# Cross-batch lookahead for the TensorE source matmuls in `phase_rows` and the GpSimd token copies in `phase_out`, with a peeled last trip

A Trainium2 kernel in raw Bass, reviewed for correctness before it was run.

## The reference

~~~python
import numpy as np
import jax
import jax.numpy as jnp
def _softmax(x, axis=-1):
    return jax.nn.softmax(x, axis=axis)
def _gelu(x):
    return jax.nn.gelu(x, approximate=True)
def _silu(x):
    return jax.nn.silu(x)
def _sigmoid(x):
    return jax.nn.sigmoid(x)
def _layernorm(x, axis=-1, eps=1e-05):
    m = jnp.mean(x, axis=axis, keepdims=True)
    v = jnp.var(x, axis=axis, keepdims=True)
    return (x - m) / jnp.sqrt(v + eps)
def _scatter_add(tgt, idx, src, axis=0):
    return tgt.at[idx].add(src)
def _segment_sum(src, seg, n):
    return jax.ops.segment_sum(src, seg, n)
kernel_name = 'mk_sandwich_d2_jaxref_r4_bbf901'
def setup_inputs(seed: int=0):
    np.random.seed(seed)
    _w = jnp.asarray
    def _L0_attn_setup():
        import jax, jax.numpy as jnp
        import numpy as np
        B, T, C = (4, 512, 256)
        def wkv(k, v, w, u, reverse):
            def step(carry, kv):
                num, den, mx = carry
                k_t, v_t = kv
                ku = k_t + u
                m = jnp.maximum(mx, ku)
                e1 = jnp.exp(mx - m)
                e2 = jnp.exp(ku - m)
                y = (e1 * num + e2 * v_t) / (e1 * den + e2)
                mw = mx + w
                mn = jnp.maximum(mw, k_t)
                e1s = jnp.exp(mw - mn)
                e2s = jnp.exp(k_t - mn)
                return ((e1s * num + e2s * v_t, e1s * den + e2s, mn), y)
            z = jnp.zeros_like(k[:, 0])
            init = (z, z, jnp.full_like(z, -1e+38))
            ks = jnp.swapaxes(k, 0, 1)
            vs = jnp.swapaxes(v, 0, 1)
            _, ys = jax.lax.scan(step, init, (ks, vs), reverse=reverse)
            return jnp.swapaxes(ys, 0, 1)
        key = jax.random.key(seed)
        k1, k2, k3, k4, k5, k6, k7 = jax.random.split(key, 7)
        x = jax.random.normal(k1, (B, T, C), dtype=jnp.float32)
        rkv_w = jax.random.normal(k2, (6 * C, C), dtype=jnp.float32) / np.sqrt(C)
        out_w = jax.random.normal(k3, (C, 2 * C), dtype=jnp.float32) / np.sqrt(2 * C)
        time_decay = jax.random.uniform(k4, (C,), jnp.float32, -6.0, -5.0)
        time_first = jax.random.uniform(k5, (C,), jnp.float32, -3.0, 0.0)
        time_decay_rev = jax.random.uniform(k6, (C,), jnp.float32, -6.0, -5.0)
        time_first_rev = jax.random.uniform(k7, (C,), jnp.float32, -3.0, 0.0)
        return {'x': x, 'rkv_w': rkv_w, 'out_w': out_w, 'time_decay': time_decay, 'time_first': time_first, 'time_decay_rev': time_decay_rev, 'time_first_rev': time_first_rev}
    _L0_attn_in = _L0_attn_setup()
    def _L0_ffn_setup():
        import jax, jax.numpy as jnp
        import numpy as np
        B, S, D, E, H, K = (64, 512, 256, 32, 1024, 8)
        key = jax.random.key(seed)
        k0, k1, k2, k3 = jax.random.split(key, 4)
        x = jax.random.normal(k0, (B, S, D), jnp.float32)
        gate_w = jax.random.normal(k1, (E, D), jnp.float32) * (1.0 / np.sqrt(D))
        gate_b = jnp.zeros((E,), jnp.float32)
        w1 = jax.random.normal(k2, (E, D + 1, H), jnp.float32) * (1.0 / np.sqrt(D + 1))
        w2 = jax.random.normal(k3, (E, H + 1, D), jnp.float32) * (1.0 / np.sqrt(H + 1))
        return {'x': x, 'gate_w': gate_w, 'gate_b': gate_b, 'w1': w1, 'w2': w2}
    _L0_ffn_in = _L0_ffn_setup()
    def _L1_attn_setup():
        import jax, jax.numpy as jnp
        import numpy as np
        HIDDEN = 256
        N_HEAD = 16
        HEAD_DIM = HIDDEN // N_HEAD
        BATCH = 1
        SEQ = 1024
        THETA = 10000.0
        def _rope_cos_sin(seq_len, head_dim, dtype=jnp.float32):
            inv_freq = 1.0 / THETA ** (jnp.arange(0, head_dim, 2, dtype=dtype) / head_dim)
            t = jnp.arange(seq_len, dtype=dtype)
            freqs = jnp.outer(t, inv_freq)
            return (jnp.cos(freqs), jnp.sin(freqs))
        def _apply_rope(x, cos, sin):
            x2 = x.reshape(*x.shape[:-1], -1, 2)
            x_re, x_im = (x2[..., 0], x2[..., 1])
            c = cos[None, :, None, :]
            s = sin[None, :, None, :]
            out_re = x_re * c - x_im * s
            out_im = x_re * s + x_im * c
            out = jnp.stack([out_re, out_im], axis=-1)
            return out.reshape(x.shape)
        key = jax.random.key(seed)
        kx, kq, kk, kv = jax.random.split(key, 4)
        scale = 1.0 / np.sqrt(HIDDEN)
        return {'x': jax.random.normal(kx, (BATCH, SEQ, HIDDEN), dtype=jnp.float32), 'wq': jax.random.normal(kq, (HIDDEN, HIDDEN), dtype=jnp.float32) * scale, 'wk': jax.random.normal(kk, (HIDDEN, HIDDEN), dtype=jnp.float32) * scale, 'wv': jax.random.normal(kv, (HIDDEN, HIDDEN), dtype=jnp.float32) * scale}
    _L1_attn_in = _L1_attn_setup()
    def _L1_ffn_setup():
        import jax, jax.numpy as jnp
        import numpy as np
        B, T, D, E, H = (4, 512, 256, 4, 8)
        EPS = 1e-05
        def _uniform(k, shape, bound):
            return jax.random.uniform(k, shape, jnp.float32, -bound, bound)
        def _layernorm(x, w, b):
            mu = jnp.mean(x, axis=-1, keepdims=True)
            var = jnp.mean(jnp.square(x - mu), axis=-1, keepdims=True)
            return (x - mu) * jax.lax.rsqrt(var + EPS) * w + b
        key = jax.random.key(seed)
        ks = jax.random.split(key, 12)
        wb = np.sqrt(6.0 / D) / np.sqrt(6.0)
        wb = 1.0 / np.sqrt(D)
        return {'x': jax.random.normal(ks[0], (B, T, D), jnp.float32), 'router_prob': jax.random.uniform(ks[1], (B, T, E), jnp.float32), 'norm_w': jnp.ones((D,), jnp.float32), 'norm_b': jnp.zeros((D,), jnp.float32), 'q_w': _uniform(ks[2], (D, D), wb), 'q_b': _uniform(ks[3], (D,), wb), 'k_w': _uniform(ks[4], (D, D), wb), 'k_b': _uniform(ks[5], (D,), wb), 'v_w': _uniform(ks[6], (D, D), wb), 'v_b': _uniform(ks[7], (D,), wb), 'o_w': _uniform(ks[8], (D, D), wb), 'o_b': _uniform(ks[9], (D,), wb)}
    _L1_ffn_in = _L1_ffn_setup()
    _d = {'L0_attn_x': _L0_attn_in['x'], 'L0_attn_rkv_w': _L0_attn_in['rkv_w'], 'L0_attn_out_w': _L0_attn_in['out_w'], 'L0_attn_time_decay': _L0_attn_in['time_decay'], 'L0_attn_time_first': _L0_attn_in['time_first'], 'L0_attn_time_decay_rev': _L0_attn_in['time_decay_rev'], 'L0_attn_time_first_rev': _L0_attn_in['time_first_rev'], 'L0_ffn_gate_w': _L0_ffn_in['gate_w'], 'L0_ffn_gate_b': _L0_ffn_in['gate_b'], 'L0_ffn_w1': _L0_ffn_in['w1'], 'L0_ffn_w2': _L0_ffn_in['w2'], 'L1_attn_wq': _L1_attn_in['wq'], 'L1_attn_wk': _L1_attn_in['wk'], 'L1_attn_wv': _L1_attn_in['wv'], 'L1_ffn_router_prob': _L1_ffn_in['router_prob'], 'L1_ffn_norm_w': _L1_ffn_in['norm_w'], 'L1_ffn_norm_b': _L1_ffn_in['norm_b'], 'L1_ffn_q_w': _L1_ffn_in['q_w'], 'L1_ffn_q_b': _L1_ffn_in['q_b'], 'L1_ffn_k_w': _L1_ffn_in['k_w'], 'L1_ffn_k_b': _L1_ffn_in['k_b'], 'L1_ffn_v_w': _L1_ffn_in['v_w'], 'L1_ffn_v_b': _L1_ffn_in['v_b'], 'L1_ffn_o_w': _L1_ffn_in['o_w'], 'L1_ffn_o_b': _L1_ffn_in['o_b']}
    _x0 = _d['L0_attn_x']
    _d['L0_attn_x'] = jax.random.normal(jax.random.fold_in(jax.random.key(seed), 1), (4, 2048, 256), dtype=_x0.dtype)
    del _x0
    return _d
def reference(L0_attn_x, L0_attn_rkv_w, L0_attn_out_w, L0_attn_time_decay, L0_attn_time_first, L0_attn_time_decay_rev, L0_attn_time_first_rev, L0_ffn_gate_w, L0_ffn_gate_b, L0_ffn_w1, L0_ffn_w2, L1_attn_wq, L1_attn_wk, L1_attn_wv, L1_ffn_router_prob, L1_ffn_norm_w, L1_ffn_norm_b, L1_ffn_q_w, L1_ffn_q_b, L1_ffn_k_w, L1_ffn_k_b, L1_ffn_v_w, L1_ffn_v_b, L1_ffn_o_w, L1_ffn_o_b):
    def _L0_attn_ref(x, rkv_w, out_w, time_decay, time_first, time_decay_rev, time_first_rev):
        import jax, jax.numpy as jnp
        import numpy as np
        B, T, C = (4, 512, 256)
        def wkv(k, v, w, u, reverse):
            def step(carry, kv):
                num, den, mx = carry
                k_t, v_t = kv
                ku = k_t + u
                m = jnp.maximum(mx, ku)
                e1 = jnp.exp(mx - m)
                e2 = jnp.exp(ku - m)
                y = (e1 * num + e2 * v_t) / (e1 * den + e2)
                mw = mx + w
                mn = jnp.maximum(mw, k_t)
                e1s = jnp.exp(mw - mn)
                e2s = jnp.exp(k_t - mn)
                return ((e1s * num + e2s * v_t, e1s * den + e2s, mn), y)
            z = jnp.zeros_like(k[:, 0])
            init = (z, z, jnp.full_like(z, -1e+38))
            ks = jnp.swapaxes(k, 0, 1)
            vs = jnp.swapaxes(v, 0, 1)
            _, ys = jax.lax.scan(step, init, (ks, vs), reverse=reverse)
            return jnp.swapaxes(ys, 0, 1)
        b, t, c = x.shape
        rkv = jnp.einsum('btc,dc->btd', x, rkv_w).reshape(b, t, 2, 3, c)
        r_f, k_f, v_f = (rkv[:, :, 0, 0], rkv[:, :, 0, 1], rkv[:, :, 0, 2])
        r_b, k_b, v_b = (rkv[:, :, 1, 0], rkv[:, :, 1, 1], rkv[:, :, 1, 2])
        out_f = jax.nn.sigmoid(r_f) * wkv(k_f, v_f, -jnp.exp(time_decay), time_first, False)
        out_b = jax.nn.sigmoid(r_b) * wkv(k_b, v_b, -jnp.exp(time_decay_rev), time_first_rev, True)
        out_cat = jnp.concatenate([out_f, out_b], axis=-1)
        return jnp.einsum('btd,cd->btc', out_cat, out_w)
    def _L0_ffn_ref(x, gate_w, gate_b, w1, w2):
        import jax, jax.numpy as jnp
        import numpy as np
        B, S, D, E, H, K = (64, 512, 256, 32, 1024, 8)
        b, s, d = x.shape
        logits = jnp.einsum('bsd,ed->bse', x, gate_w) + gate_b
        probs = jax.nn.softmax(logits, axis=-2)
        vals_t, idx_t = jax.lax.top_k(probs.transpose(0, 2, 1), K)
        vals = vals_t.transpose(0, 2, 1)
        idx = idx_t.transpose(0, 2, 1)
        flat_idx = idx.reshape(b, K * E)
        tok = jnp.take_along_axis(x, flat_idx[:, :, None], axis=1)
        tok = tok.reshape(b, K, E, d)
        merged = jnp.einsum('bked,bke->bed', tok, vals)
        ones = jnp.ones(merged.shape[:-1] + (1,), merged.dtype)
        h = jnp.einsum('bei,eih->beh', jnp.concatenate([merged, ones], -1), w1)
        h = jax.nn.gelu(h, approximate=False)
        o = jnp.einsum('bej,ejo->beo', jnp.concatenate([h, ones], -1), w2)
        out_tok = jnp.einsum('beo,bke->bkeo', o, vals).reshape(b, K * E, d)
        out = jnp.zeros_like(x).at[jnp.arange(b)[:, None], flat_idx].add(out_tok)
        return out
    def _L1_attn_ref(x, wq, wk, wv):
        import jax, jax.numpy as jnp
        import numpy as np
        HIDDEN = 256
        N_HEAD = 16
        HEAD_DIM = HIDDEN // N_HEAD
        BATCH = 1
        SEQ = 1024
        THETA = 10000.0
        def _rope_cos_sin(seq_len, head_dim, dtype=jnp.float32):
            inv_freq = 1.0 / THETA ** (jnp.arange(0, head_dim, 2, dtype=dtype) / head_dim)
            t = jnp.arange(seq_len, dtype=dtype)
            freqs = jnp.outer(t, inv_freq)
            return (jnp.cos(freqs), jnp.sin(freqs))
        def _apply_rope(x, cos, sin):
            x2 = x.reshape(*x.shape[:-1], -1, 2)
            x_re, x_im = (x2[..., 0], x2[..., 1])
            c = cos[None, :, None, :]
            s = sin[None, :, None, :]
            out_re = x_re * c - x_im * s
            out_im = x_re * s + x_im * c
            out = jnp.stack([out_re, out_im], axis=-1)
            return out.reshape(x.shape)
        B, S, _ = x.shape
        xq = (x @ wq.T).reshape(B, S, N_HEAD, HEAD_DIM).astype(jnp.float32)
        xk = (x @ wk.T).reshape(B, S, N_HEAD, HEAD_DIM).astype(jnp.float32)
        xv = (x @ wv.T).reshape(B, S, N_HEAD, HEAD_DIM).astype(jnp.float32)
        cos, sin = _rope_cos_sin(S, HEAD_DIM)
        q = _apply_rope(xq, cos, sin)
        k = _apply_rope(xk, cos, sin)
        scores = jnp.einsum('bqhd,bkhd->bhqk', q, k) / jnp.sqrt(jnp.asarray(HEAD_DIM, dtype=q.dtype))
        attn = jax.nn.softmax(scores, axis=-1)
        out = jnp.einsum('bhqk,bkhd->bqhd', attn, xv)
        return out.reshape(B, S, N_HEAD * HEAD_DIM)
    def _L1_ffn_ref(x, router_prob, norm_w, norm_b, q_w, q_b, k_w, k_b, v_w, v_b, o_w, o_b):
        import jax, jax.numpy as jnp
        import numpy as np
        B, T, D, E, H = (4, 512, 256, 4, 8)
        EPS = 1e-05
        def _uniform(k, shape, bound):
            return jax.random.uniform(k, shape, jnp.float32, -bound, bound)
        def _layernorm(x, w, b):
            mu = jnp.mean(x, axis=-1, keepdims=True)
            var = jnp.mean(jnp.square(x - mu), axis=-1, keepdims=True)
            return (x - mu) * jax.lax.rsqrt(var + EPS) * w + b
        e_cnt = router_prob.shape[2]
        b, t, d = x.shape
        n = t // e_cnt
        h = H
        scale = d ** (-0.5)
        qs, ks_, vs = ([], [], [])
        for e in range(e_cnt):
            xe = x[:, e * n:(e + 1) * n, :]
            xn = _layernorm(xe, norm_w, norm_b)
            m = d // 2 ** e
            xm = xn[..., :m]
            qs.append(jnp.einsum('bnm,dm->bnd', xm, q_w[:, :m]) + q_b)
            ks_.append(jnp.einsum('bnm,dm->bnd', xm, k_w[:, :m]) + k_b)
            vs.append(jnp.einsum('bnm,dm->bnd', xm, v_w[:, :m]) + v_b)
        q = jnp.concatenate(qs, axis=1)
        k = jnp.concatenate(ks_, axis=1)
        v = jnp.concatenate(vs, axis=1)
        dh = d // h
        q = q.reshape(b, t, h, dh).transpose(0, 2, 1, 3)
        k = k.reshape(b, t, h, dh).transpose(0, 2, 1, 3)
        v = v.reshape(b, t, h, dh).transpose(0, 2, 1, 3)
        attn = jnp.einsum('bhqd,bhkd->bhqk', q, k) * scale
        attn = jax.nn.softmax(attn, axis=-1)
        attn_out = jnp.einsum('bhqk,bhkd->bhqd', attn, v)
        attn_out = attn_out.transpose(0, 2, 1, 3).reshape(b, t, d)
        outs = []
        for e in range(e_cnt):
            sl = slice(e * n, (e + 1) * n)
            m = d // 2 ** e
            xm = attn_out[:, sl, :m]
            out = jnp.einsum('bnm,om->bno', xm, o_w[:m, :m]) + o_b[:m]
            pad = d - m
            if pad:
                out = jnp.pad(out, ((0, 0), (0, 0), (0, pad)))
            outs.append(out + x[:, sl, :])
        return jnp.concatenate(outs, axis=1)
    x = L0_attn_x
    x = x + _layernorm(_L0_attn_ref(_layernorm(x, axis=-1), L0_attn_rkv_w, L0_attn_out_w, L0_attn_time_decay, L0_attn_time_first, L0_attn_time_decay_rev, L0_attn_time_first_rev), axis=-1)
    x = x + _layernorm(_L0_ffn_ref(_layernorm(x, axis=-1), L0_ffn_gate_w, L0_ffn_gate_b, L0_ffn_w1, L0_ffn_w2), axis=-1)
    x = x + _layernorm(_L1_attn_ref(_layernorm(x, axis=-1), L1_attn_wq, L1_attn_wk, L1_attn_wv), axis=-1)
    x = x + _layernorm(_L1_ffn_ref(_layernorm(x, axis=-1), L1_ffn_router_prob, L1_ffn_norm_w, L1_ffn_norm_b, L1_ffn_q_w, L1_ffn_q_b, L1_ffn_k_w, L1_ffn_k_b, L1_ffn_v_w, L1_ffn_v_b, L1_ffn_o_w, L1_ffn_o_b), axis=-1)
    return x
_drawn_inputs = setup_inputs
def setup_inputs(seed=0):
    import zlib
    import numpy as np
    out = dict(_drawn_inputs(seed))
    spreads = {'L0_ffn_gate_b': (0.0, 2.0), 'L1_ffn_norm_w': (1.0, 0.6), 'L1_ffn_norm_b': (0.0, 0.8)}
    factors = {'L0_attn_time_first': 48.098,
     'L0_attn_time_first_rev': 40.612,
     'L1_ffn_q_w': 8.0,
     'L1_ffn_q_b': 62.871,
     'L1_ffn_k_w': 8.0,
     'L1_ffn_k_b': 64.0,
     'L1_ffn_v_b': 8.0,
     'L1_ffn_o_b': 6.043}
    for name, (base, spread) in spreads.items():
        noise = np.random.default_rng([zlib.crc32(name.encode()), seed]).standard_normal(out[name].shape)
        drawn = base * np.exp(spread * noise) if base else spread * noise
        out[name] = jnp.asarray(drawn.astype(out[name].dtype))
    for name, factor in factors.items():
        out[name] = (out[name] * factor).astype(out[name].dtype)
    return out
~~~

## The kernel before

This version passed the check below.

Parts that the change does not touch are left out, as marked.

~~~python
from contextlib import ExitStack
import concourse.bass as bass
from concourse import mybir
F32 = mybir.dt.float32
F32R = mybir.dt.float32r
ALU = mybir.AluOpType
ACT = mybir.ActivationFunctionType
AX_X = mybir.AxisListType.X
P = 128
B, T, D = 4, 2048, 256
TOK = B * T
GT = 512
J = GT // P
NG = TOK // GT
CC = D // P
EPS = 1e-5
def wait(eng, sem, value, step=None):
    if isinstance(value, int):
        if value > 0:
            eng.wait_ge(sem, value)
        return
    eng.wait_ge(sem, value)
    if step is not None:
        eng.sem_inc(step, 1)
def peeled(eng, n, body):
    body(0)
    if n > 1:
        with eng.Fori(1, n) as i:
            body(i)
class Chain:
    def __init__(self, eng, sem, per_round, step=None):
        self.eng, self.sem, self.per, self.step = eng, sem, per_round, step
        self.i, self.k = 0, 0
    def start(self, i):
        self.i, self.k = i, 0
    def mark(self, ins):
        self.k += 1
        assert self.k <= self.per
        ins.then_inc(self.sem, 1)
    def settle(self, apart=False):
        wait(self.eng, self.sem, self.i * self.per + self.k, self.step if apart else None)
    def link(self, ins, apart=False):
        self.mark(ins)
        self.settle(apart)
    def end(self):
        assert self.k == self.per, self.k
class Mem:
    def __init__(self, nc, ctx, tag):
        self.nc, self.ctx, self.tag, self.sems = nc, ctx, tag, []
        ctx.callback(self.clear)
    def clear(self):
        self.nc.clear_and_free_semaphores(self.sems)
        self.nc.all_engine_barrier()
    def sb(self, name, shape, dt=F32):
        return self.ctx.enter_context(self.nc.sbuf_tensor(f"{self.tag}_{name}", shape, dt))
    def ps(self, name, shape, dt=F32):
        return self.ctx.enter_context(self.nc.psum_tensor(f"{self.tag}_{name}", shape, dt))
    def sem(self, name):
        self.sems.append(self.nc.alloc_semaphore(name=f"{self.tag}_{name}"))
        return self.sems[-1]
def group(v, g):
    if isinstance(g, int):
        return v[g]
    n = len(v.shape)
    axes = " ".join("abcdef"[:n - 1])
    return v[bass.ds(g, 1)].rearrange(f"o {axes} -> (o a) {' '.join('abcdef'[1:n - 1])}")
def tokens(ap):
    return ap.rearrange("(g j p) n -> g p j n", j=J, p=P)
LN_LINKS = 2
def ln_stats(nc, ch, src, stats, mv, var_ready):
    for j in range(J):
        ins = nc.vector.bn_stats(stats[:, j, :], src[:, j, :])
    ch.link(ins, apart=True)
    for j in range(J):
        ins = nc.vector.bn_aggr(mv[:, j, :], stats[:, j, :])
    ins.then_inc(var_ready, 1)
def ln_rstd(nc, ch, mv, veps, rstd, nhalf, rstd_ready):
    ch.link(nc.gpsimd.tensor_scalar(veps[:, :], mv[:, :, 1], EPS, None, ALU.add))
    nc.gpsimd.tensor_tensor(rstd[:, :], veps[:, :], nhalf[:, :], ALU.pow).then_inc(rstd_ready, 1)
def ln_apply(nc, src, mv, rstd, dst):
# ... lines 81 to 84 left out
def phase_norm_x(nc, x_v, ident_d, xnT_d):
    with ExitStack() as ctx:
        m = Mem(nc, ctx, "nx")
        X = [m.sb(f"X{u}", [P, J, D]) for u in range(2)]
        XN = [m.sb(f"XN{u}", [P, J, D]) for u in range(2)]
        XT = [m.sb(f"XT{u}", [P, CC, GT]) for u in range(2)]
# ... lines 91 to 96 left out
        PT = [m.ps(f"PT{u}", [P, CC, GT]) for u in range(2)]
        loaded = [m.sem(f"loaded{u}") for u in range(2)]
        stored = [m.sem(f"stored{u}") for u in range(2)]
        const_ld, half_set, var_ready, rstd_ready, xn_ready = (m.sem(n) for n in (
            "const_ld", "half_set", "var_ready", "rstd_ready", "xn_ready"))
        turned, evac, dve_chain, pool_chain, dve_step, pool_step = (m.sem(n) for n in (
            "turned", "evac", "dve_chain", "pool_chain", "dve_step", "pool_step"))
        out_v = xnT_d.rearrange("c p (g t) -> g p c t", t=GT)
        block = ctx.enter_context(nc.Block())
        R = NG // 2
        @block.sync
        def _(sp):
            sp.dma_start(ident[:, :], ident_d).then_inc(const_ld, 16)
            def body(i):
                for u in range(2):
                    wait(sp, xn_ready, 2 * i + u - 1)
                    sp.dma_start(X[u][:, :, :], group(x_v, 2 * i + u)).then_inc(loaded[u], 16)
            peeled(sp, R, body)
        @block.vector
        def _(dve):
            ch = Chain(dve, dve_chain, 2, dve_step)
            def body(i):
                ch.start(i)
                for u in range(2):
# ... lines 121 to 123 left out
                    wait(dve, rstd_ready, g + 1)
                    wait(dve, turned, g - 1)
                    ln_apply(nc, X[u], mv, rstd, XN[u]).then_inc(xn_ready, 1)
            peeled(dve, R, body)
        @block.gpsimd
        def _(pool):
# ... lines 130 to 132 left out
            def body(i):
                ch.start(i)
                for u in range(2):
# ... lines 136 to 138 left out
                    ln_rstd(nc, ch, mv, veps, rstd, nhalf, rstd_ready)
            peeled(pool, R, body)
        @block.tensor
        def _(pe):
            pe.wait_ge(const_ld, 16)
            def body(i):
                for u in range(2):
# ... lines 146 to 148 left out
                    for c in range(CC):
                        for j in range(J):
                            ins = nc.tensor.transpose(PT[u][:, c, j * P:(j + 1) * P],
                                                      XN[u][:, j, c * P:(c + 1) * P], ident[:, :])
                    ins.then_inc(turned, 1)
            peeled(pe, R, body)
        @block.scalar
        def _(act):
            def body(i):
                for u in range(2):
                    g = 2 * i + u
                    wait(act, turned, g + 1)
                    wait(act, stored[u], 16 * i)
                    nc.scalar.activation(XT[u][:, :, :], PT[u][:, :, :], ACT.Copy).then_inc(evac, 1)
                    wait(act, evac, g + 1)
                    act.dma_start(group(out_v, g), XT[u][:, :, :]).then_inc(stored[u], 16)
            peeled(act, R, body)
            for u in range(2):
                act.wait_ge(stored[u], 16 * R)
def phase_attention(nc, tag, H, DH, qkv_d, out_d, ident_d, sel_d):
    N = B * H
    NBLK = T // P
    NS = 3 * DH
    ROW_M = 96
    assert NS <= ROW_M and N % 4 == 0
    W = 512
    NCH = T // W
    STEPS = NCH * NBLK // 2
    SPC = NBLK // 2
    VW = 32 if DH + 1 <= 32 else 64
    NGRP = P // VW
    NMX = NBLK * T // 512
    MX_FROM = 18
    MX_EARLY = NMX * (STEPS - MX_FROM) // STEPS
    TURN_AT = 20
    TR_AT = (2, 4, 6, 8, 10, 12, 14, 16)
    FO_LAG = 3
    UNR = 4
    NPB = 8
    def spread(first, last, steps):
        n = last - first
        return [range(first + n * t // steps, first + n * (t + 1) // steps) for t in range(steps)]
    mx_of = [(1, x) for x in spread(MX_EARLY, NMX, MX_FROM)] + \
            [(2, x) for x in spread(0, MX_EARLY, STEPS - MX_FROM)]
    with ExitStack() as ctx:
        m = Mem(nc, ctx, tag)
        QKV = [m.sb(f"QKV{u}", [P, 3, NBLK, DH]) for u in range(2)]
        QS = m.sb("QS", [P, NBLK, NS], F32R)
        KS = m.sb("KS", [P, NBLK, NS], F32R)
        VS = [m.sb(f"VS{u}", [P, NBLK, VW]) for u in range(UNR)]
        QT = [m.sb(f"QT{u}", [P, T], F32R) for u in range(UNR)]
        KT = [m.sb(f"KT{u}", [P, T], F32R) for u in range(UNR)]
        PB = [m.sb(f"PB{u}", [P, 2, W]) for u in range(NPB)]
        AVS = [m.sb(f"AVS{u}", [P, W]) for u in range(2)]
        O = [m.sb(f"O{u}", [P, NBLK, DH]) for u in range(2)]
        NM4 = m.sb("NM4", [P, NBLK, T // 512])
        NM = m.sb("NM", [P, NBLK])
        NMF = m.sb("NMF", [NBLK, P])
        NMR = m.sb("NMR", [NBLK, 2, P], F32R)
        REC = m.sb("REC", [P, W // P])
        ident = m.sb("ident", [P, P])
        SEL = m.sb("SEL", [P, DH + 1])
        SP_ = [m.ps(f"S{u}", [P, 2, W]) for u in range(2)]
        MX = [m.ps(f"MX{u}", [P, 512]) for u in range(2)]
        AV = m.ps("AV", [P, W])
        MISC = m.ps("MISC", [P, 512])
        FO = MISC[:, 0:(W // P) * VW].rearrange("p (a b) -> p a b", b=VW)
# ... lines 216 to 225 left out
        block = ctx.enter_context(nc.Block())
        def rounds(eng, window):
            for n in range(UNR):
                window(n, n)
# ... lines 230 to 266 left out
        def _(pool):
# ... lines 268 to 294 left out
            def m_parts(it, s):
                wait(pool, split_done, min(it + 3, N) if isinstance(it, int) else it + 3)
                wait(pool, mrow, 32 * it)
                wait(pool, nmt_got, it + 1, pool_step)
# ... lines 299 to 313 left out
        def _(pe):
# ... lines 315 to 326 left out
            def max_scores(it, s, x):
# ... lines 328 to 331 left out
                nc.tensor.matmul(MX[x % 2][:, :], QT[s % UNR][0:ROW_M, b * P:(b + 1) * P],
                                 KT[s % UNR][0:ROW_M, c * 512:(c + 1) * 512],
                                 start=True, stop=True).then_inc(mx_put, 1)
            def max_turn(it, free):
                wait(pe, nm_ready, it + 1)
# ... lines 337 to 450 left out
        def _(dve):
            def maxima(it, x):
# ... lines 453 to 456 left out
                nc.vector.tensor_reduce(NM4[:, b, c:c + 1], MX[x % 2][:, :], AX_X, ALU.max,
                                        negate=True).then_inc(mx_got, 1)
                if x == NMX - 1:
                    wait(dve, mx_got, NMX * it + NMX)
# ... lines 461 to 489 left out
def phase_wkv(nc, xnT_d, wT_d, decay_d, first_d, ycat_d):
    TC = 1024
    UNITS = [(dr, h, c) for dr in range(2) for h in range(CC) for c in range(T // TC)]
    NU = len(UNITS)
    with ExitStack() as ctx:
        m = Mem(nc, ctx, "wkv")
        WT = m.sb("WT", [P, CC, 6 * D])
        XT = m.sb("XT", [P, CC, T])
        K, V, R = ([m.sb(f"{q}{u}", [P, TC]) for u in range(4)] for q in "KVR")
        MN, NUM, DEN = ([m.sb(f"{q}{u}", [P, TC + 1]) for u in range(2)] for q in ("MN", "NUM", "DEN"))
# ... lines 500 to 506 left out
        PQ = [m.ps(f"PQ{q}", [P, TC]) for q in range(3)]
# ... lines 508 to 516 left out
        ROW = {0: 1, 1: 2, 2: 0}
# ... lines 518 to 585 left out
        def _(pool):
            def body(b):
                for n, (dr, h, c) in enumerate(UNITS):
# ... lines 589 to 596 left out
                    wait(pool, dd, g + 1, step)
                    nc.gpsimd.tensor_scalar(E2[s][:, :], E1[s][:, :], 0.0, None, ALU.min).then_inc(pd, 1)
                    wait(pool, ex, 4 * g + 2)
                    nc.gpsimd.tensor_tensor(EV[s][:, :], E2S[s][:, :], V[n % 4][:, :],
# ... lines 601 to 606 left out
        def _(dve):
            dve.wait_ge(w_exp, 1)
            nc.vector.tensor_scalar(w[:, :], w[:, :], -1.0, None, ALU.mult).then_inc(w_ready, 1)
            dve.wait_ge(w_ready, 1)
            LINKS = 10
# ... lines 612 to 670 left out
EXPERTS = 32
HEADS1, DH1 = 16, 16
HEADS2, DH2 = 8, 32
def phase_rows(nc, tag, src_kind, src, x_d, xnew_d, ident_d, post_kind, post, xn_d=None):
    E4 = T // GT
    NL = 3 if post_kind == "sliced" else 2
    H, DH = (HEADS1, DH1) if post_kind == "rope" else (HEADS2, DH2)
    with ExitStack() as ctx:
        m = Mem(nc, ctx, tag)
        X = [m.sb(f"X{u}", [P, J, D]) for u in range(2)]
        XN = [m.sb(f"XN{u}", [P, J, D]) for u in range(2)]
        TMP = m.sb("TMP", [P, J, D])
        XT = [m.sb(f"XT{u}", [P, CC, GT]) for u in range(2)]
# ... lines 684 to 687 left out
        PT = m.ps("PT", [P, CC, GT])
        if src_kind != "heads":
            PA = m.ps("PA", [P, J, D])
        if src_kind == "scan":
            A = [m.sb(f"A{u}", [P, 2 * CC, GT]) for u in range(2)]
            OW = m.sb("OW", [P, 2 * CC, D])
        elif src_kind == "experts":
            A = [m.sb(f"A{u}", [EXPERTS, GT]) for u in range(2)]
            A2 = [m.sb(f"A2{u}", [EXPERTS, D]) for u in range(2)]
        else:
            A = [m.sb(f"A{u}", [P, HEADS1, J, DH1]) for u in range(2)]
        if post_kind == "gate":
            GW = m.sb("GW", [P, CC, EXPERTS])
            GB = m.sb("GB", [EXPERTS, 1])
            LG = [m.sb(f"LG{u}", [EXPERTS, GT]) for u in range(2)]
            PG = m.ps("PG", [EXPERTS, GT])
            TILES = 1
        else:
            WQ = m.sb("WQ", [P, CC, 3 * D])
            QB = m.sb("QB", [P, H, 3, T // P, DH])
            PO = [m.ps(f"PO{u}", [P, 2, 512]) for u in range(2 if src_kind != "heads" else 2)]
            TILES = J
        if post_kind == "rope":
            ROPE = m.sb("ROPE", [P, T // P, 2, 2, DH // 2])
            RT = [m.sb(f"RT{k}", [P, 2, H, DH // 2]) for k in range(4)]
        if post_kind == "sliced":
            XI = [m.sb(f"XI{u}", [P, J, D]) for u in range(2)]
            NW = m.sb("NW", [P, 2, D])
            BIAS = m.sb("BIAS", [P, 3, D])
# ... lines 717 to 723 left out
        NCONST = 1 + {"scan": 1}.get(src_kind, 0) + {"gate": 2, "rope": 2, "sliced": 4}[post_kind]
        A_LOADS = 2 if src_kind == "experts" else 1
        SG = max(1, 512 // (J * DH * 4))
# ... lines 727 to 729 left out
        def before(b, e):
            if e > 0:
                return b, e - 1
            return None if isinstance(b, int) and b == 0 else (b - 1, E4 - 1)
        def qb_free(b, e):
            return 48 * (E4 // SG) * b + 48 * (e // SG + 1 - E4 // SG)
        @block.sync
        def _(sp):
# ... lines 738 to 753 left out
            def load(b, e):
# ... lines 755 to 757 left out
                if src_kind == "scan":
                    sp.dma_start(A[u][:, :, :], group(src[0].rearrange("q p (g t) -> g p q t", t=GT), g))\
                        .then_inc(a_ld[u], 16)
                elif src_kind == "experts":
                    wb = group(src[0], b)
                    sp.dma_start(A[u][:, :], wb[:, e * GT:(e + 1) * GT]).then_inc(a_ld[u], 16)
                    sp.dma_start(A2[u][:, :], group(src[1], b)).then_inc(a_ld[u], 16)
                else:
                    ab = group(src[0].rearrange("(b h) p n d -> b p h n d", b=B), b)
                    sp.dma_start(A[u][:, :, :, :], ab[:, :, e * J:(e + 1) * J, :]).then_inc(a_ld[u], 16)
                wait(sp, xn_ready, g - 1, sstep)
                wait(sp, x_st[u], 8 * E4 * b + 16 * (e // 2), sstep)
                sp.dma_start(X[u][:, :, :], group(tokens(x_d), g)).then_inc(x_ld[u], 16)
            def store(b, e):
                g, u = E4 * b + e, e % 2
                wait(sp, xnew, g + 1, sstep)
                sp.dma_start(group(tokens(xnew_d), g), X[u][:, :, :]).then_inc(x_st[u], 16)
                if xn_d is not None:
                    wait(sp, xn_ready, g + 1, sstep)
                    sp.dma_start(group(tokens(xn_d), g), XN[u][:, :, :]).then_inc(n_st[u], 16)
# ... lines 778 to 790 left out
            def body(b):
                for e in range(E4):
                    load(b, e)
                    if before(b, e):
# ... lines 795 to 797 left out
                        elif before(b, 0):
                            store_post(b - 1, E4 + e - 2)
            peeled(sp, B, body)
            store(B - 1, E4 - 1)
            store_post(B - 1, E4 - 2)
            store_post(B - 1, E4 - 1)
            for u in range(2):
                sp.wait_ge(x_st[u], 8 * B * E4)
                if xn_d is not None:
                    sp.wait_ge(n_st[u], 8 * B * E4)
                if post_kind == "gate":
# ... lines 809 to 812 left out
        def _(pool):
            nc.gpsimd.memset(nhalf[:, :], -0.5).then_inc(half_set, 1)
            pool.wait_ge(half_set, 1)
            def body(b):
                for e in range(E4):
                    for k in range(NL):
                        r = NL * (E4 * b + e) + k
                        wait(pool, var, r + 1, pstep)
                        nc.gpsimd.tensor_scalar(veps[k][:, :], mv[k][:, :, 1], EPS, None,
                                                ALU.add).then_inc(pool_chain, 1)
                        wait(pool, pool_chain, r + 1)
                        nc.gpsimd.tensor_tensor(rstd[k][:, :], veps[k][:, :], nhalf[:, :],
                                                ALU.pow).then_inc(rs, 1)
            peeled(pool, B, body)
        @block.tensor
        def _(pe):
            pe.wait_ge(const_ld, 16 * NCONST)
            def source(b, e):
                if src_kind == "heads":
                    return
                g, u = E4 * b + e, e % 2
                wait(pe, a_ld[u], 8 * E4 * A_LOADS * b + 16 * A_LOADS * (e // 2 + 1))
                wait(pe, xnew, g, pe_step)
                for j in range(J):
# ... lines 837 to 841 left out
                    else:
                        ins = nc.tensor.matmul(PA[:, j, :], A[u][:, t], A2[u][:, :], start=True, stop=True)
                ins.then_inc(a_done, 1)
            def turn(b, e):
                g, u = E4 * b + e, e % 2
                S = XI if post_kind == "sliced" else XN
                wait(pe, inner, g + 1)
                wait(pe, xt, g)
                for c in range(CC):
                    for j in range(J):
                        ins = nc.tensor.transpose(PT[:, c, j * P:(j + 1) * P],
                                                  S[u][:, j, c * P:(c + 1) * P], ident[:, :])
                ins.then_inc(turned, 1)
            def project(b, e):
                g, u = E4 * b + e, e % 2
                wait(pe, xt, g + 1)
                if post_kind == "gate":
                    wait(pe, post_done, g, pe_step)
                    for c in range(CC):
                        ins = nc.tensor.matmul(PG[:, :], GW[:, c, :], XT[u][:, c, :],
                                               start=(c == 0), stop=(c == CC - 1))
                    ins.then_inc(proj, 1)
                    return
                rows = D >> e if post_kind == "sliced" else D
                ks = [min(P, rows - c * P) for c in range(CC) if rows > c * P]
                for j in range(J):
                    wait(pe, post_done, TILES * g + j - 1, pe_step)
                    wait(pe, v_done, TILES * g + j - 1, pe_step)
                    for lo, n in ((0, 512), (512, 3 * D - 512)):
                        for c, k in enumerate(ks):
                            ins = nc.tensor.matmul(PO[j % 2][:, lo // 512, 0:n],
                                                   XT[u][0:k, c, j * P:(j + 1) * P], WQ[0:k, c, lo:lo + n],
                                                   start=(c == 0), stop=(c == len(ks) - 1))
                    ins.then_inc(proj, 1)
            def body(b):
                for e in range(E4):
                    if e == 0:
                        source(b, e)
                    if before(b, e):
                        project(*before(b, e))
                    if e + 1 < E4:
                        source(b, e + 1)
                    turn(b, e)
            peeled(pe, B, body)
            project(B - 1, E4 - 1)
        @block.scalar
        def _(act):
            act.wait_ge(const_ld, 16 * NCONST)
            def copy_turned(b, e):
                g, u = E4 * b + e, e % 2
                wait(act, turned, g + 1)
                wait(act, proj, TILES * (g - 1))
                nc.scalar.activation(XT[u][:, :, :], PT[:, :, :], ACT.Copy).then_inc(xt, 1)
            def post_act(b, e):
                g, u = E4 * b + e, e % 2
                if post_kind == "gate":
                    wait(act, proj, g + 1)
                    wait(act, l_st[u], 8 * E4 * b + 16 * (e // 2))
                    nc.scalar.activation(LG[u][:, :], PG[:, :], ACT.Identity, bias=GB[:, 0:1])\
                        .then_inc(post_done, 1)
                    return
                wait(act, stored_b, qb_free(b, e))
                for j in range(J):
                    wait(act, proj, TILES * g + j + 1)
                    v = PO[j % 2][:, 1, 0:D].rearrange("p (h d) -> p h d", d=DH)
                    if post_kind == "rope":
                        nc.scalar.activation(QB[:, :, 2, J * e + j, :], v, ACT.Copy).then_inc(v_done, 1)
            def body(b):
                for e in range(E4):
                    if before(b, e):
                        post_act(*before(b, e))
                    copy_turned(b, e)
            peeled(act, B, body)
            post_act(B - 1, E4 - 1)
        @block.vector
        def _(dve):
            dve.wait_ge(const_ld, 16 * NCONST)
            ALINKS = NL + 1 + (2 if post_kind == "sliced" else 0)
            ch = Chain(dve, chain, ALINKS * E4, step)
            if post_kind == "sliced":
                nc.vector.tensor_scalar(BIAS[:, 0, :], BIAS[:, 0, :], D ** -0.5, None, ALU.mult).then_inc(bias_ready, 1)
                dve.wait_ge(bias_ready, 1)
            def ln(k, b, e, part, srcs, dst=None):
                r = NL * (E4 * b + e) + k
                if part == 0:
                    for j in range(J):
                        ins = nc.vector.bn_stats(stats[k][:, j, :], srcs[j])
                    ch.link(ins, apart=True)
                    for j in range(J):
                        ins = nc.vector.bn_aggr(mv[k][:, j, :], stats[k][:, j, :])
# ... lines 932 to 971 left out
            def body(b):
                ch.start(b)
                for e in range(E4):
                    g, u = E4 * b + e, e % 2
                    prev = before(b, e) if post_kind != "gate" else None
                    if src_kind == "heads":
                        wait(dve, a_ld[u], 8 * E4 * b + 16 * (e // 2 + 1))
                    else:
                        wait(dve, a_done, g + 1)
# ... lines 981 to 988 left out
                    if prev:
                        post_dve(*prev, range(0, J // 2))
                    if xn_d is not None:
                        wait(dve, n_st[u], 8 * E4 * b + 16 * (e // 2))
                    wait(dve, turned, g - 1)
                    ln(1, b, e, 1, xt_, XN[u]).then_inc(xn_ready, 1)
                    if prev and post_kind == "rope":
                        post_dve(*prev, range(J // 2, J))
                    if post_kind == "sliced":
# ... lines 998 to 1005 left out
                        nc.vector.tensor_tensor(XI[u][:, :, :], XI[u][:, :, :],
                                                NW[:, 1:2, :].to_broadcast([P, J, D]), ALU.add).then_inc(xi_ready, 1)
                ch.end()
            peeled(dve, B, body)
            if post_kind != "gate":
                post_dve(B - 1, E4 - 1, range(J))
def phase_experts(nc, lg_d, xn_d, w1_d, w2_d, pick_d, ident_d, w_d, o_d):
    HID = 1024
    NB, HC = T // P, HID // P
    NE = EXPERTS
    EG = NE // 4
    BE = B * NE
    with ExitStack() as ctx:
        m = Mem(nc, ctx, "moe")
        LG = m.sb("LG", [BE, T])
        TOP = m.sb("TOP", [BE, 8])
        RP = m.sb("RP", [BE, T])
        nmax, total, rtotal = (m.sb(n, [BE, 1]) for n in ("nmax", "total", "rtotal"))
        WTS = m.sb("WTS", [P, NB, BE])
        XB = [m.sb(f"XB{u}", [P, NB, D]) for u in range(2)]
        MTS = m.sb("MTS", [P, CC, NE, B])
        ME = m.sb("ME", [P, CC, 4, B])
        PICK = m.sb("PICK", [NE, NE, B])
        PK = m.sb("PK", [NE, 4, B])
# ... lines 1030 to 1033 left out
        HS = m.sb("HS", [P, HID])
        HT = m.sb("HT", [P, HC, 4, B])
        OS = m.sb("OS", [P, EG, D])
        ident = m.sb("ident", [P, P])
        PH = m.ps("PH", [P, HID])
        TP = m.ps("TP", [P, HC, P])
        PM = m.ps("PM", [P, 512])
        PO = m.ps("PO", [P, 512])
# ... lines 1042 to 1088 left out
        def _(dve):
            nc.vector.memset(HS[:, :], 0.0).then_inc(zeroed, 1)
            dve.wait_ge(lg_ld, 16)
            nc.vector.tensor_reduce(nmax[:, :], LG[:, :], AX_X, ALU.max, negate=True).then_inc(nmax_done, 1)
            dve.wait_ge(exp_done, 1)
            nc.vector.reciprocal(rtotal[:, :], total[:, :]).then_inc(soft, 1)
            dve.wait_ge(soft, 1)
            nc.vector.tensor_scalar(LG[:, :], LG[:, :], rtotal[:, 0:1], None, ALU.mult).then_inc(soft, 1)
            dve.wait_ge(soft, 2)
            nc.vector.max(TOP[:, :], LG[:, :]).then_inc(soft, 1)
# ... lines 1099 to 1111 left out
            def round_(eg):
# ... lines 1113 to 1123 left out
                for k in range(4):
                    dst = OS[32 * k:32 * k + B, eg, :] if isinstance(eg, int) else \
                        OS[32 * k:32 * k + B, bass.ds(eg, 1), :].rearrange("p a d -> p (a d)")
                    nc.vector.tensor_copy(dst, PO[32 * k:32 * k + B, 0:D]).then_inc(o_got, 1)
            peeled(dve, EG, round_)
        @block.scalar
        def _(act):
# ... lines 1131 to 1134 left out
            def round_(eg):
                wait(act, t_put, eg, act_step)
                wait(act, h_put, eg + 1, act_step)
                for k in range(4):
                    nc.scalar.activation(HS[32 * k:32 * k + B, :], PH[32 * k:32 * k + B, :], ACT.Gelu)\
                        .then_inc(h_got, 1)
            peeled(act, EG, round_)
        @block.tensor
        def _(pe):
# ... lines 1144 to 1187 left out
            def body(i):
                for u in range(2):
                    round_(2 * i + u, u, i)
            peeled(pe, EG // 2, body)
def phase_out(nc, ao_d, ow_d, ob_d, xl_d, x_d, ident_d, out_d):
    E4 = T // GT
    DH, H = DH2, HEADS2
    HPC = P // DH
    with ExitStack() as ctx:
        m = Mem(nc, ctx, "fin")
        A = [m.sb(f"A{u}", [P, H, J, DH]) for u in range(2)]
        AB = m.sb("AB", [P, J, H, DH])
        X = [m.sb(f"X{u}", [P, J, D]) for u in range(2)]
        Z = [m.sb(f"Z{u}", [P, J, D]) for u in range(2)]
        TMP = m.sb("TMP", [P, J, D])
        AT = m.sb("AT", [P, CC, GT])
        OW = m.sb("OW", [P, CC, D])
        OB = m.sb("OB", [P, D])
# ... lines 1206 to 1209 left out
        PT = m.ps("PT", [P, CC, GT])
        PA = m.ps("PA", [P, J, D])
        names = ("const_ld", "half_set", "by_token", "turned", "at_ready", "a_done", "summed", "chain", "var", "rs", "xnew",
                 "pool_chain", "step", "pstep", "sstep", "pe_step")
        (const_ld, half_set, by_token, turned, at_ready, a_done, summed, chain, var, rs, xnew,
         pool_chain, step, pstep, sstep, pe_step) = (m.sem(n) for n in names)
        a_ld, x_ld, z_ld, x_st = ([m.sem(f"{n}{u}") for u in range(2)] for n in ("a_ld", "x_ld", "z_ld", "x_st"))
        block = ctx.enter_context(nc.Block())
        def nth(b, e):
            return 8 * E4 * b + 16 * (e // 2 + 1)
        @block.sync
        def _(sp):
# ... lines 1222 to 1224 left out
            def load(b, e):
                g, u = E4 * b + e, e % 2
                ab = group(ao_d.rearrange("(b h) p n d -> b p h n d", b=B), b)
                wait(sp, by_token, g - 1, sstep)
                sp.dma_start(A[u][:, :, :, :], ab[:, :, e * J:(e + 1) * J, :]).then_inc(a_ld[u], 16)
                wait(sp, xnew, g - 1, sstep)
                sp.dma_start(Z[u][:, :, :], group(tokens(xl_d), g)).then_inc(z_ld[u], 16)
                wait(sp, x_st[u], nth(b, e) - 16, sstep)
                sp.dma_start(X[u][:, :, :], group(tokens(x_d), g)).then_inc(x_ld[u], 16)
            def body(b):
                for e in range(E4):
                    load(b, e)
            peeled(sp, B, body)
            for u in range(2):
                sp.wait_ge(x_st[u], 8 * B * E4)
        @block.tensor
        def _(pe):
            pe.wait_ge(const_ld, 48)
            def body(b):
                for e in range(E4):
                    g, u, mm = E4 * b + e, e % 2, D >> e
                    chunks = [(c, min(P, mm - c * P)) for c in range(CC) if mm > c * P]
                    wait(pe, by_token, g + 1, pe_step)
                    wait(pe, at_ready, g, pe_step)
                    for c, k in chunks:
                        for j in range(J):
                            ins = nc.tensor.transpose(PT[:, c, j * P:(j + 1) * P],
                                                      AB[:, j, c * HPC:(c + 1) * HPC, :], ident[:, :])
                    ins.then_inc(turned, 1)
                    wait(pe, at_ready, g + 1, pe_step)
                    wait(pe, summed, g, pe_step)
                    for j in range(J):
                        for c, k in chunks:
                            ins = nc.tensor.matmul(PA[:, j, 0:mm], AT[0:k, c, j * P:(j + 1) * P], OW[0:k, c, 0:mm],
                                                   start=(c == 0), stop=(c == len(chunks) - 1))
                    ins.then_inc(a_done, 1)
            peeled(pe, B, body)
        @block.scalar
        def _(act):
            def body(b):
                for e in range(E4):
                    g, u, mm = E4 * b + e, e % 2, D >> e
                    n = max(1, mm // P)
                    wait(act, turned, g + 1)
                    wait(act, a_done, g)
                    nc.scalar.activation(AT[:, 0:n, :], PT[:, 0:n, :], ACT.Copy).then_inc(at_ready, 1)
                    if e > 0 or not isinstance(b, int) or b > 0:
                        store(g - 1, 1 - u)
            def store(g, u):
                wait(act, xnew, g + 1)
                act.dma_start(group(tokens(out_d), g), X[u][:, :, :]).then_inc(x_st[u], 16)
            peeled(act, B, body)
            store(B * E4 - 1, 1)
        @block.gpsimd
        def _(pool):
            nc.gpsimd.memset(nhalf[:, :], -0.5).then_inc(half_set, 1)
            pool.wait_ge(half_set, 1)
            def body(b):
                for e in range(E4):
                    g, u = E4 * b + e, e % 2
                    wait(pool, turned, g)
                    wait(pool, a_ld[u], nth(b, e), pstep)
                    nc.gpsimd.tensor_copy(AB[:, :, :, :].rearrange("p j h d -> p h j d"), A[u][:, :, :, :])\
                        .then_inc(by_token, 1)
                    wait(pool, var, g + 1, pstep)
                    nc.gpsimd.tensor_scalar(veps[:, :], mv[:, :, 1], EPS, None, ALU.add).then_inc(pool_chain, 1)
                    wait(pool, pool_chain, g + 1)
                    nc.gpsimd.tensor_tensor(rstd[:, :], veps[:, :], nhalf[:, :], ALU.pow).then_inc(rs, 1)
            peeled(pool, B, body)
        @block.vector
        def _(dve):
            ch = Chain(dve, chain, 3 * E4, step)
            dve.wait_ge(const_ld, 48)
            def body(b):
                ch.start(b)
                for e in range(E4):
                    g, u, mm = E4 * b + e, e % 2, D >> e
                    wait(dve, z_ld[u], nth(b, e))
                    ch.link(nc.vector.tensor_tensor(Z[u][:, :, 0:mm], Z[u][:, :, 0:mm],
                                                    OB[:, 0:mm].unsqueeze(1).to_broadcast([P, J, mm]), ALU.add))
                    wait(dve, a_done, g + 1)
                    nc.vector.tensor_tensor(Z[u][:, :, 0:mm], Z[u][:, :, 0:mm], PA[:, :, 0:mm],
                                            ALU.add).then_inc(summed, 1)
                    wait(dve, summed, g + 1, step)
                    ln_stats(nc, ch, Z[u], stats, mv, var)
                    wait(dve, rs, g + 1)
                    ch.link(ln_apply(nc, Z[u], mv, rstd, TMP))
                    wait(dve, x_ld[u], nth(b, e))
                    nc.vector.tensor_tensor(X[u][:, :, :], X[u][:, :, :], TMP[:, :, :], ALU.add).then_inc(xnew, 1)
                ch.end()
            peeled(dve, B, body)
def sandwich(nc, d, out_d):
    def dram(name, shape):
        return nc.dram_tensor(name, shape, F32, kind="Internal").ap()
    xnT = dram("xnT", [CC, P, TOK])
    ycat = dram("ycat", [2 * CC, P, TOK])
    x1, xn2, x2, x3, xl = (dram(n, [TOK, D]) for n in ("x1", "xn2", "x2", "x3", "xl"))
    logits, routed = (dram(n, [B, EXPERTS, T]) for n in ("logits", "routed"))
    expert_out = dram("expert_out", [B, EXPERTS, D])
    qkv1 = dram("qkv1", [B * HEADS1, P, 3, T // P, DH1])
    ao1 = dram("ao1", [B * HEADS1, P, T // P, DH1])
    qkv2 = dram("qkv2", [B * HEADS2, P, 3, T // P, DH2])
    ao2 = dram("ao2", [B * HEADS2, P, T // P, DH2])
    ident = d["ident"]
    phase_norm_x(nc, tokens(d["x"]), ident, xnT)
# ... lines 1330 to 1339 left out
def kernel(**inputs):
    import numpy as _np
    import concourse.bacc as _bacc
    from concourse.bass_utils import run_bass_kernel_spmd as _run
    a = {k: _np.asarray(v) for k, v in inputs.items()}
    def columns(name):
        return _np.stack([a[name], a[name + "_rev"]]).reshape(2 * CC, P).T
    def selector(dh):
        width = 32 if dh + 1 <= 32 else 64
        return (_np.arange(P)[:, None] % width == _np.arange(dh + 1)[None, :]).astype(_np.float32)
    freq = (1.0 / 10000.0 ** (_np.arange(0, DH1, 2, dtype=_np.float32) / DH1)).astype(_np.float32)
    angle = _np.outer(_np.arange(T, dtype=_np.float32), freq)
    rope = _np.stack([_np.cos(angle), _np.sin(angle)], 1)
    rope = _np.stack([rope * DH1 ** -0.5, rope], 2).reshape(T // P, P, 2, 2, DH1 // 2)
    arrays = {
# ... lines 1355 to 1370 left out
        "ident": _np.eye(P, dtype=_np.float32),
        "pick": _np.repeat(_np.eye(EXPERTS, dtype=_np.float32)[:, :, None], B, axis=2),
        "rope": rope.transpose(1, 0, 2, 3, 4).astype(_np.float32),
        "sel1": selector(DH1),
        "sel2": selector(DH2),
    }
    nc = _bacc.Bacc("TRN2", target_bir_lowering=False, num_devices=1)
    feed, views = {}, {}
    for name, v in arrays.items():
        feed[f"in_{name}"] = _np.ascontiguousarray(v)
        views[name] = nc.dram_tensor(f"in_{name}", v.shape, F32, kind="ExternalInput").ap()
    out_d = nc.dram_tensor("out_0", (TOK, D), F32, kind="ExternalOutput").ap()
# ... lines 1383 to 1386 left out
~~~

## The change

Both row phases work through sixteen 512-token groups as four batches of four. TensorE previously issued the next group's source product ahead of the current turn only inside a batch, and GpSimd gathered heads into token order only at the start of a group. The change adds `following(b, e, n)`, which names the next group even across a batch edge, so the source product and the token copy always run one group ahead. `peeled` gains `last=True`, which also peels the final batch so that the last group has no successor to issue.

~~~diff
--- before.py
+++ after.py
@@ -21,13 +21,20 @@
         return
     eng.wait_ge(sem, value)
     if step is not None:
         eng.sem_inc(step, 1)
-def peeled(eng, n, body):
+def peeled(eng, n, body, last=False):
     body(0)
-    if n > 1:
-        with eng.Fori(1, n) as i:
+    end = n - 1 if last else n
+    if end > 1:
+        with eng.Fori(1, end) as i:
             body(i)
+    if last:
+        body(n - 1)
+def following(b, e, n):
+    if e + 1 < n:
+        return b, e + 1
+    return None if isinstance(b, int) and b == B - 1 else (b + 1, 0)
 class Chain:
     def __init__(self, eng, sem, per_round, step=None):
         self.eng, self.sem, self.per, self.step = eng, sem, per_round, step
         self.i, self.k = 0, 0
@@ -874,16 +881,16 @@
                                                    start=(c == 0), stop=(c == len(ks) - 1))
                     ins.then_inc(proj, 1)
             def body(b):
                 for e in range(E4):
-                    if e == 0:
+                    if e == 0 and isinstance(b, int) and b == 0:
                         source(b, e)
                     if before(b, e):
                         project(*before(b, e))
-                    if e + 1 < E4:
-                        source(b, e + 1)
+                    if following(b, e, E4):
+                        source(*following(b, e, E4))
                     turn(b, e)
-            peeled(pe, B, body)
+            peeled(pe, B, body, last=True)
             project(B - 1, E4 - 1)
         @block.scalar
         def _(act):
             act.wait_ge(const_ld, 16 * NCONST)
@@ -1278,20 +1285,26 @@
         @block.gpsimd
         def _(pool):
             nc.gpsimd.memset(nhalf[:, :], -0.5).then_inc(half_set, 1)
             pool.wait_ge(half_set, 1)
+            def by_tokens(b, e):
+                g, u = E4 * b + e, e % 2
+                wait(pool, turned, g)
+                wait(pool, a_ld[u], nth(b, e), pstep)
+                nc.gpsimd.tensor_copy(AB[:, :, :, :].rearrange("p j h d -> p h j d"), A[u][:, :, :, :])\
+                    .then_inc(by_token, 1)
             def body(b):
                 for e in range(E4):
-                    g, u = E4 * b + e, e % 2
-                    wait(pool, turned, g)
-                    wait(pool, a_ld[u], nth(b, e), pstep)
-                    nc.gpsimd.tensor_copy(AB[:, :, :, :].rearrange("p j h d -> p h j d"), A[u][:, :, :, :])\
-                        .then_inc(by_token, 1)
+                    g = E4 * b + e
+                    if e == 0 and isinstance(b, int) and b == 0:
+                        by_tokens(b, e)
+                    if following(b, e, E4):
+                        by_tokens(*following(b, e, E4))
                     wait(pool, var, g + 1, pstep)
                     nc.gpsimd.tensor_scalar(veps[:, :], mv[:, :, 1], EPS, None, ALU.add).then_inc(pool_chain, 1)
                     wait(pool, pool_chain, g + 1)
                     nc.gpsimd.tensor_tensor(rstd[:, :], veps[:, :], nhalf[:, :], ALU.pow).then_inc(rs, 1)
-            peeled(pool, B, body)
+            peeled(pool, B, body, last=True)
         @block.vector
         def _(dve):
             ch = Chain(dve, chain, 3 * E4, step)
             dve.wait_ge(const_ld, 48)
~~~

## The check

The check is the build for the chip, then a run in the instruction-level simulator with its race detector on. The run must end, and the outputs must be finite and agree with the reference within bounds. The ways it can end:

A. it passes
B. a data race: two accesses to the same memory (SBUF, PSUM or DRAM) that nothing orders, a PSUM bank conflict among them
C. a semaphore race: a wait that different increments can meet, or an increment or clear that is not ordered with a wait and can change what the wait sees
D. deadlock or hang: instructions wait on each other for ever, whether the build finds the cycle, the simulator stops, or the run times out
E. NaN or inf turns up in an output or on the way
F. wrong values: finite, but they differ from the reference by more than the check allows
G. a read of memory that was never written or still holds another tile's data, or an access out of bounds
H. the build refuses the kernel: no space, an operand or instruction that the hardware rules do not allow, or a check of the builder such as low-precision accumulation
I. the chip stops the program with an error

## The review, before the run

**Trip structure.** With `B = 4` and `last=True`, `peeled` emits `body(0)`, `Fori(1, 3)` and `body(3)`. In the loop `b` is a register, so `following(b, 3, 4)` gives `(b + 1, 0)`, which is right for b = 1 and 2. In `body(3)` it is an int and returns `None`. `source` runs once for group 0 and then for groups 1 to 15, so `a_done` reaches 16. `by_token` reaches 16 by the same count. Other engines keep `Fori(1, 4)`; loops are per engine, and `phase_experts` already mixes trip counts.

**`phase_rows`, deadlock on PE (highest risk).** `source(b+1, 0)` now stands before `turn(b, 3)`.
- It waits for `xnew >= 4b+4`, from DVE's group 4b+3. That group needs `a_done >= 4b+4`, from a source issued in the previous PE step.
- It needs the `A` load of group 4b+4. On the sync queue that load follows `store(b, 2)` and the earlier post stores. `store(b, 2)` needs `xnew` and perhaps `xn_ready` at 4b+3; neither needs `turn(b, 3)`.
- For rope, `project(b, 2)` precedes it. Tile j = 3 needs `post_done >= 4g+2`, so only tiles 0 and 1 of that group. DVE posts those in group 4b+3 before `wait(dve, turned, g - 1)`.
- `project(b, 3)` needs DVE's group 4b+4, hence `source(b+1, 0)`. That is issued a step earlier, so dropping `source` at e = 0 for b > 0 is sound.

These are the relations that already held for e = 0..2, shifted by one group.

**`phase_rows`, buffers.**
- `PA` is overwritten only after `wait(pe, xnew, g, pe_step)`, when DVE has finished with the previous group.
- `A[u]`: the `a_ld[u]` threshold at (b+1, 0) is `8*E4*A_LOADS*(b+1) + 16*A_LOADS`, one load past the four groups' total for that parity. The guard on the reload is in lines left out, but it is unchanged.
- `XN[u]` is still guarded by `wait(dve, turned, g - 1)`. DVE never relied on the old source-after-turn order, since the order was already this way inside a batch.
- `PT` keeps `wait(pe, xt, g)`. PSUM allocation is unchanged.
- For "heads", `source` returns at once, so only the peeling differs.

**`phase_out`, Pool order.** Pool now runs copy(g+1) before rstd(g).
- copy(g+1) needs `turned >= g+1`. PE's transposes of g need `at_ready >= g` and the matmul of g-1, which needs `summed >= g-1`, so DVE's group g-2. That needs rstd only up to g-3; Pool has finished g-1.
- It needs the load of A for g+1. Sync reaches that after `xnew >= g-1` and the output store of g-2, which need rstd(g-2). ACT issues that store after `at_ready(g-1)`. Nothing needs rstd(g).
- Example, copy(4): load(3) before it needs `xnew >= 2` and `x_st[1] >= 16`, met by rstd(1) and ACT's store in group 2.

**`phase_out`, buffers.**
- The single `AB` is rewritten only after `wait(pool, turned, g)`, when PE has read the previous contents. `by_token` cannot be two ahead of PE.
- `A[u]` for g+2 waits for `by_token >= g+1`, so `a_ld[u]` cannot run past the wait.
- `veps`, `mv` and `rstd` still follow `var` and `rs`. The Trainium skill's GPSIMD Engine Reference says consecutive Pool instructions do not synchronise the cores; the dependent pair keeps its `pool_chain` wait, and the moved copy shares no data with it.
- `PT`, `AT` and `PA` have their own `at_ready`, `a_done` and `summed` waits. None depended on Pool's old order.

**Waits and expressions.** The step increments keep their place in `source` and `by_tokens`. The int waits in `body(3)` have forms already built in `body(0)` or the old epilogue, such as three in a row before a matmul in `project(0, 1)`. `b + 1` is the same kind of expression as the existing `b - 1`.

**Numerics and shapes.** Operations and operands are identical; only issue order moves. No uninitialised read appears.

Least trust: `source(b+1, 0)` against the sync queue's order of load, store and post store, because part of that code is left out. The order visible there is uniform in the group number.

A 93%, B 1%, C 1%, D 3%, E 0%, F 1%, G 0%, H 1%, I 0%.

Forecast: A.

## The result

The version passed the check.

## Which parts matter

Each of these was run through the same check:

- the change without its part at lines 878 to 878 (from `if e == 0:`) of the kernel before: failed with a data race ("PsumBankConflict: PSUM bank conflict (core 0): DVE READ(r2_PA) and the earlier PE WRITE(r2_PA) both use PSUM bank 2, partitions 0-31, and nothing orders them: the earlier instruction is PE instruction #636 and engine DVE is only synchronized with PE instructions through #622. Two engines may not access one 2048-byte PSUM bank within the same 32-partition quadrant at the same time, reads included and whether or not their bytes overlap (here partitions 0-127 on PE and 0-127 on DVE): the bank is one single-ported RAM per partition and the hardware does not ")
- the change without its part at lines 1282 to 1288 (from `def body(b):`) of the kernel before: passed the check

## Why

**One source per group in `phase_rows`.** The new body issues `source(*following(b, e, E4))` on every step but the very last. The old start-of-batch source is kept only under `if e == 0 and isinstance(b, int) and b == 0:`. Group 0 is issued once there, groups 1 to 15 by lookahead, and `body(3)` stops at `None`. `a_done` therefore rises once per group, to 16.

The first run with a part left out decides this place. With `if e == 0:` kept, groups 4, 8 and 12 are sourced twice. Counting out group 4:
- The last step of `body(0)` issues `source(1, 0)`, which waits for `xnew >= 4` and takes `a_done` to 5.
- The first step of trip b = 1 issues `source(1, 0)` again. Its `wait(pe, xnew, g, pe_step)` asks for the same 4, already met. It stands behind `turn(0, 3)` on PE, but nothing makes it wait for DVE's read of `PA` in group 4.
- DVE's `wait(dve, a_done, g + 1)` asks for 5, which the first copy met. DVE may read `PA` while PE rewrites it.
- `a_done` is then one too high, so the wait for 6 in group 5 is met by the duplicate and not by the real source.

The tool reported a PSUM bank conflict between DVE READ(r2_PA) and PE WRITE(r2_PA), with DVE synchronized only through PE instruction #622 against a write at #636. It does not say which group was hit. The duplicate itself would write the same numbers, and the reported failure is one of order; the surplus count could also let DVE read group 4's product as group 5's (not seen in the run).

**Source before turn at the batch edge.** On PE, `source(b + 1, 0)` now stands before `turn(b, 3)`. It waits for `xnew >= 4b + 4`, held by DVE's group 4b + 3. That group's source stands one step earlier on PE, and its `wait(dve, turned, g - 1)` needs only turns through (b, 1). No cycle is visible, and the full version passed.

**Copy before rstd in `phase_out`.** On Pool, copy(g + 1) stands before rstd(g). The copy waits for `turned >= g + 1`, held by PE's transposes of g. On PE the matmul of g - 1 stands before those, and waits for `summed >= g - 1`, held by DVE's group g - 2. DVE reaches that after rstd(g - 3), which stands earlier on Pool. The load of A for g + 1 follows sync's waits of load(g), `xnew >= g - 1` and the store of g - 2; both need rstd only through g - 2.

`AB` has one buffer. `by_tokens` computes its own `g`, so its `wait(pool, turned, g)` covers the transposes that read the previous contents. Using the caller's `g` would admit the overwrite one group early (not run).

**Peeled last trip.** With a loop register at 3, `following` would return (4, 0). In `phase_out` Pool would then wait for an A load that sync never issues, ahead of rstd(15); in `phase_rows` with a scan or experts source, PE would wait likewise (both not run). `last=True` keeps b = 3 an int.

**What is not settled.** The second run, with the old Pool body restored, also passed. The lookahead in `phase_out` is thus a choice of schedule, and of the runs only the full pass bears on its safety. DVE's lines that read `PA`, and part of the sync queue, are left out above. No run shows a gain in time.

## On a chip

No chip run is shown, so whether the lookahead saves time there is open. The Trainium skill's page "PSUM — Partial Sum Buffer" says the hardware neither arbitrates nor stalls when two engines meet in one bank and quadrant, but raises an error and may return wrong data. The `xnew` and `a_done` waits around `PA` must therefore hold under real timing as well, and that they do rests on the code and the simulator pass.

## The review in hindsight

The forecast was right. The deciding step was the count: "`source` runs once for group 0 and then for groups 1 to 15, so `a_done` reaches 16", together with "`PA` is overwritten only after `wait(pe, xnew, g, pe_step)`". The run that kept the old `if e == 0:` shows that the count is needed; it left the `xnew` wait in place and so did not test that one.

One weakness is real but small. The review justified removing the old source under the deadlock heading, as "dropping `source` at e = 0 for b > 0 is sound", and put its least trust in the sync queue's order. It did not say that the removal is required, although its own count implies it. A second `source` meets the same `xnew` threshold, passes at once, and races with DVE on `PA`. The nearest failure was a bank conflict rather than a hang.

The Pool walk, with its example for copy(4), agrees with the pass. The second run neither confirms nor tests it, because it ran the old order.

## What to carry to other kernels

When a producer is moved one step ahead across a loop edge, count its issues per item over the first, middle and last trips, and check that the old issue site is gone for every trip but the first. A wait written as a threshold on the item number does not stop a second issue of the same item: it is already met, and the extra increment can let the consumer's next wait pass early. Treat a guard at the old site as part of the synchronisation; here, leaving it as it was gave a PSUM bank conflict.
